# A change to a kernel

A Trainium2 kernel in raw Bass. Each change is traced through the code before it is run; then its result is given, and at the end why.

## The inputs

From the reference program:

~~~python
kernel_name = 'mk_xattn_ffn_d2_seqx_r4_78aa73'
~~~

The reference program's inputs, by name, type and shape:

~~~text
x: float32 [8, 512, 256]
ctx_512: float32 [8, 512, 128]
L0_xattn_Wq: float32 [256, 256]
L0_xattn_bq: float32 [256]
L0_xattn_Wk: float32 [128, 256]
L0_xattn_bk: float32 [256]
L0_xattn_Wv: float32 [128, 256]
L0_xattn_bv: float32 [256]
L0_xattn_Wo: float32 [256, 256]
L0_xattn_bo: float32 [256]
L0_ffn_router_w: float32 [256, 8]
L0_ffn_router_b: float32 [8]
L0_ffn_w1: float32 [8, 256, 1024]
L0_ffn_b1: float32 [8, 1024]
L0_ffn_w2: float32 [8, 1024, 256]
L0_ffn_b2: float32 [8, 256]
L1_xattn_Wq: float32 [256, 256]
L1_xattn_Wkv: float32 [512, 128]
L1_xattn_Wo: float32 [256, 256]
L1_ffn_w_gate: float32 [704, 256]
L1_ffn_w_up: float32 [704, 256]
L1_ffn_w_down: float32 [256, 704]
~~~

## The kernel

This version passes the check below. Parts that the changes do not touch are left out, as marked.

~~~python
from contextlib import ExitStack
import concourse.bass as bass
from concourse import mybir
F32 = mybir.dt.float32
F32R = mybir.dt.float32r
I32 = mybir.dt.int32
U32 = mybir.dt.uint32
ALU = mybir.AluOpType
ACT = mybir.ActivationFunctionType
AX_X = mybir.AxisListType.X
P = 128
B, S, D, C = 8, 512, 256, 128
# ... lines 13 to 16 left out
KD = D // P
# ... lines 18 to 33 left out
def reached(eng, sem, value):
    if not isinstance(value, int) or value > 0:
        eng.wait_ge(sem, value)
class Stats:
    def __init__(self, nc, ctx, tag, x_sb, shift, rstd):
        def sb(name, shape):
            return ctx.enter_context(nc.sbuf_tensor(f"{name}_{tag}", shape, F32))
        def sem(name):
            return ctx.enter_context(nc.semaphore(f"{name}_{tag}"))
# ... lines 43 to 52 left out
    def finish(self, dve):
# ... lines 54 to 59 left out
        v.tensor_scalar(self.var[:, :], self.mv[:, :, 1], EPS, None, ALU.add).then_inc(self.var_ready, 1)
# ... lines 61 to 64 left out
        chain.then(v.tensor_scalar(self.t1[:, :], self.t1[:, :], -0.5, 1.5, ALU.mult, ALU.add))
# ... lines 66 to 87 left out
class AttentionWeights:
    def __init__(self, nc, ctx, tag, weights, biases):
        def sb(name, shape, dt=F32):
            return ctx.enter_context(nc.sbuf_tensor(f"{name}_{tag}", shape, dt))
        wq_in, wk_in, wv_in, wo_in = weights
        self.nc, self.tag = nc, tag
        self.wq_hi, self.wq_lo = sb("wq_hi", [P, KD, D], F32R), sb("wq_lo", [P, KD, D], F32R)
        self.wk_hi, self.wk_lo = sb("wk_hi", [P, D], F32R), sb("wk_lo", [P, D], F32R)
        self.wv_hi, self.wv_lo = sb("wv_hi", [P, D], F32R), sb("wv_lo", [P, D], F32R)
        self.wo_hi, self.wo_lo = sb("wo_hi", [P, KD, D], F32R), sb("wo_lo", [P, KD, D], F32R)
# ... lines 98 to 107 left out
        if self.biased:
            self.bq, self.bk = sb("bq", [P, KD]), sb("bk", [P, KD])
            self.bv, self.bo = sb("bv", [P, D]), sb("bo", [P, D])
# ... lines 111 to 189 left out
    def __init__(self, slots, after=None, first=False, last=False):
        self.slots, self.n, self.at = [], {"mx": 0, "act": 0, "dve": 0}, {}
        banks = list(after.banks) if after else [None] * SIDE_BANKS
        self.bank = after.bank if after else 0
# ... lines 194 to 208 left out
def plus(before, n, times=1):
    return {k: before[k] + n[k] * times for k in n}
def attention(nc, x_sb, ident, shift, rstd, ctxT, w, tag, background=()):
# ... lines 212 to 215 left out
    with ExitStack() as ctx:
        def sb(name, shape, dt=F32):
            return ctx.enter_context(nc.sbuf_tensor(f"{name}_{tag}", shape, dt))
        def sem(name):
            return ctx.enter_context(nc.semaphore(f"{name}_{tag}"))
        q_hi, q_lo = sb("q_hi", [P, KD, S], F32R), sb("q_lo", [P, KD, S], F32R)
        k_hi, k_lo = sb("k_hi", [P, KD, S], F32R), sb("k_lo", [P, KD, S], F32R)
        z = sb("z", [P, TB, D])
        zT_hi, zT_lo = sb("zT_hi", [P, KD, S], F32R), sb("zT_lo", [P, KD, S], F32R)
        c_raw = sb("c_raw", [P, S])
        c_hi, c_lo = sb("c_hi", [P, S], F32R), sb("c_lo", [P, S], F32R)
        v_new = sb("v_new", [P, TB, D])
# ... lines 228 to 232 left out
        o = sb("o", [P, TB, D])
# ... lines 234 to 237 left out
        s_bank = [ctx.enter_context(nc.psum_tensor(f"s_bank{i}_{tag}", [P, 2, S], F32)) for i in range(2)]
        o_bank = ctx.enter_context(nc.psum_tensor(f"o_bank_{tag}", [P, S], F32))
        side_bank = [ctx.enter_context(nc.psum_tensor(f"side_bank{i}_{tag}", [P, S], F32))
# ... lines 241 to 350 left out
        def _(pool):
# ... lines 352 to 359 left out
            def low_z(count):
                low(count, zT_lo, turned[:, :, :], zT_hi, split_z)
# ... lines 362 to 365 left out
            def add_output_bias(b):
# ... lines 367 to 370 left out
                nc.gpsimd.tensor_tensor(xb, xb, bo[:, :].unsqueeze(1).broadcast_to([P, TB, D]),
                                        ALU.add).then_inc(bo_added, 1)
            low_context(0)
            low_projection(0, k_hi, k_lo, split_k)
            low_z(1)
# ... lines 376 to 378 left out
            def body(b, tasks, before, first, last):
# ... lines 380 to 387 left out
                else:
                    bv4 = bv[:, :].rearrange("p (h d) -> p h d", h=H).unsqueeze(1).broadcast_to([P, TB, H, DH])
                    made = nc.gpsimd.tensor_tensor(v_ones[:, :, :, 0:DH], v4, bv4, ALU.add)
                made.then_inc(v_ready, 1)
                if not last:
                    low_z(highs)
# ... lines 394 to 404 left out
        def _(act):
            def read(n, name, args, helper):
                act.wait_ge(full["act"], n + 1)
                i = args[0]
                if name == "V":
                    done = nc.scalar.activation(v_new[:, 2 * i:2 * i + 2, :],
                                                helper[:, :].rearrange("p (t n) -> p t n", t=2), ACT.Copy)
                elif name in ("ZT", "OZ"):
                    done = nc.scalar.activation(turned[:, i, :], helper[:, :], ACT.Copy)
                else:
                    dst, bias = (q_lo, bq) if name == "Q" else (k_lo, bk)
                    if not w.biased:
                        done = nc.scalar.activation(dst[:, i, :].bitcast(F32), helper[:, :], ACT.Copy)
                    else:
                        done = nc.scalar.activation(dst[:, i, :].bitcast(F32), helper[:, :], ACT.Identity,
                                                    bias=bias[:, i:i + 1])
                done.then_inc(free["act"], 1)
            def high_context(b):
                act.wait_ge(c_load, b * 16 + 16)
                nc.scalar.activation(c_hi[:, :], c_raw[:, :], ACT.Copy).then_inc(c_high, 1)
            def copy_group(b, g, turned_before):
                act.wait_ge(pv_done, b * 16 + 4 * g)
                act.wait_ge(full["dve"], turned_before)
                nc.scalar.activation(oT_sb[:, :], o_bank[:, :], ACT.Copy).then_inc(o_copied, 1)
            def normalise(b, t):
                nt = b * TB + t
                nc.scalar.activation(z[:, t, :], x_sb[:, bass.ds(nt, 1), :].rearrange("p a d -> p (a d)"),
                                     ACT.Identity, bias=shift[:, bass.ds(nt, 1)],
# ... lines 433 to 484 left out
        def _(dve):
            def high(name, n):
                dve.wait_ge(free["act"], n + 1)
                hi, whole = {"ZT": (zT_hi, turned), "OZ": (oz_hi, turned), "Q": (q_hi, q_lo), "K": (k_hi, k_lo)}[name]
# ... lines 489 to 496 left out
            def read(n, name, args, helper, b, groups):
# ... lines 498 to 511 left out
                else:
# ... lines 513 to 515 left out
                    done = nc.vector.tensor_tensor(xt, helper[:, :].rearrange("p (t n) -> p t n", t=2), xt, ALU.add)
# ... lines 517 to 544 left out
        def _(pe):
            def three(out, hi_w, lo_w, hi_x, lo_x, start, stop):
                nc.tensor.matmul(out, hi_w, hi_x, start=start, stop=False)
                nc.tensor.matmul(out, hi_w, lo_x, start=False, stop=False)
                return nc.tensor.matmul(out, lo_w, hi_x, start=False, stop=stop)
# ... lines 550 to 561 left out
            def fill(name, args, a, b, groups, due):
                i = args[0]
                if name == "ZT":
                    if i == 0:
                        pe.wait_ge(z_ready, b * TB + TB)
                    for t in range(TB):
                        done = nc.tensor.transpose(a[:, t * P:(t + 1) * P], z[:, t, i * P:(i + 1) * P], ident)
                elif name == "Q":
# ... lines 570 to 572 left out
                    for k in range(KD):
                        done = three(a[:, :], wq_hi[:, k, ms], wq_lo[:, k, ms], zT_hi[:, k, :], zT_lo[:, k, :],
                                     k == 0, k == KD - 1)
                elif name == "K":
# ... lines 577 to 579 left out
                    done = three(a[:, :], wk_hi[:, ms], wk_lo[:, ms], c_hi[:, :], c_lo[:, :], True, True)
                elif name == "V":
                    for j in range(2):
                        ts = slice((2 * i + j) * P, (2 * i + j + 1) * P)
                        done = three(a[:, j * D:(j + 1) * D], c_hi[:, ts], c_lo[:, ts], wv_hi[:, :], wv_lo[:, :],
                                     True, True)
                elif name == "MT":
                    pe.wait_ge(free["mx"], due)
                    done = nc.tensor.transpose(a[0:HG * TB, 0:P], mx[:, i, :], ident)
                elif name == "OT":
                    pe.wait_ge(o_copied, groups + 1)
                    for t in range(TB):
                        done = nc.tensor.transpose(a[:, t * P:(t + 1) * P], oT_sb[:, t * P:(t + 1) * P], ident)
                elif name == "OZ":
                    if i == 0:
                        pe.wait_ge(free["dve"], due)
                    for t in range(TB):
                        done = nc.tensor.transpose(a[:, t * P:(t + 1) * P], o[:, t, i * P:(i + 1) * P], ident)
                else:
                    if i == 0:
                        pe.wait_ge(split_oz, b + 1)
                    for j in range(2):
                        ts = slice((2 * i + j) * P, (2 * i + j + 1) * P)
                        for k in range(KD):
                            done = three(a[:, j * D:(j + 1) * D], oz_hi[:, k, ts], oz_lo[:, k, ts], wo_hi[:, k, :],
# ... lines 605 to 674 left out
I = 704
IK = -(-I // P)
BLOCK = 16
HALF = I // 2
# ... lines 679 to 681 left out
class Quantizer:
# ... lines 683 to 691 left out
    def steps(self, src):
# ... lines 693 to 700 left out
        yield v.tensor_tensor(self.v[:, :, :], self.v[:, :, :], self.magic[:, :, :], ALU.add)
        yield v.tensor_tensor(self.v[:, :, :], self.v[:, :, :], self.magic[:, :, :], ALU.subtract)
def fp4_weight_shapes():
    return [(f"{name}_{part}", shape) for name, shape in (("wg", [P, KD, I]), ("wu", [P, KD, I]), ("wd", [P, IK, D]))
            for part in ("hi", "lo")]
def fp4_weights(nc, ident, w_in, kept, beside):
    with ExitStack() as ctx:
        parts = [ctx.enter_context(nc.sbuf_tensor(f"w4_{name}", shape, F32R)) for name, shape in fp4_weight_shapes()]
        wg, wu, wd = parts[0:2], parts[2:4], parts[4:6]
        def sb(name, shape, dt=F32):
            return ctx.enter_context(nc.sbuf_tensor(f"w4_{name}", shape, dt))
        def sem(name):
            return ctx.enter_context(nc.semaphore(f"w4_{name}"))
        raw = [sb("raw_g", [P, IK, D]), sb("raw_u", [P, IK, D]), sb("raw_d", [P, KD, IK * P])]
        quant = Quantizer(nc, sb, "w", IK * P * KD // BLOCK)
        banks = [ctx.enter_context(nc.psum_tensor(f"w4_bank{i}", [P, 4, P], F32)) for i in range(2)]
# ... lines 717 to 741 left out
        with nc.Block() as block:
# ... lines 743 to 777 left out
            def _(pe):
                for n, (m, sources, _, _, _) in enumerate(groups):
# ... lines 780 to 782 left out
                    for j, src in enumerate(sources):
                        last = nc.tensor.transpose(banks[n % 2][:, j, :], src, ident)
                    last.then_inc(turned, 1)
            @block.scalar
            def _(act):
                for n, (_, _, hi, _, width) in enumerate(groups):
                    act.wait_ge(turned, n + 1)
                    nc.scalar.activation(hi, shaped(banks[n % 2], width, hi), ACT.Copy).then_inc(hi_made, 1)
PAIR = 2
PAIRS = NT // PAIR
def fp4_network(nc, x_sb, ident, shift, rstd, weights, w_load, out):
    with ExitStack() as ctx:
        def sb(name, shape, dt=F32):
            return ctx.enter_context(nc.sbuf_tensor(f"f4_{name}", shape, dt))
        def sem(name):
            return ctx.enter_context(nc.semaphore(f"f4_{name}"))
        wg, wu, wd = weights[0:2], weights[2:4], weights[4:6]
        z = sb("z", [P, PAIR, D])
        zq = sb("zq", [P, PAIR, D])
        zT_raw = [sb(f"zT_raw{r}", [P, KD, PAIR * P]) for r in range(2)]
        zT_hi = [sb(f"zT_hi{r}", [P, KD, PAIR * P], F32R) for r in range(2)]
        zT_lo = [sb(f"zT_lo{r}", [P, KD, PAIR * P], F32R) for r in range(2)]
# ... lines 805 to 810 left out
        x_quant = Quantizer(nc, sb, "x", PAIR * D // BLOCK)
        h_quant = [Quantizer(nc, sb, f"h{r}", PAIR * I // BLOCK) for r in range(2)]
        def bank(name, n=1):
            return ctx.enter_context(nc.psum_tensor(f"f4_{name}", [P, n, 512], F32))
        zT_bank, gate_bank, up_bank, hT_bank, down_bank = bank("zT_bank"), bank("gate_bank", 2), \
# ... lines 816 to 822 left out
        zT_lo_ready = sem("zT_lo")
# ... lines 824 to 843 left out
        def over_turns(eng, stages):
# ... lines 845 to 848 left out
            def turn(u, r):
                for what, ahead in stages:
                    if not isinstance(u, int) or 0 <= u + ahead < PAIRS:
                        what(u + ahead, (r + ahead) % 2)
            for u in range(low, begin):
                turn(u, u % 2)
            with eng.Fori(0, count) as j:
                turn(j * 2 + begin, 0)
                turn(j * 2 + (begin + 1), 1)
            for u in range(begin + 2 * count, high):
                turn(u, u % 2)
# ... lines 860 to 868 left out
        def _(pool):
            nc.gpsimd.memset(hq[:, :, I:IK * P], 0.0).then_inc(padded, 1)
            def scale_z(u, r):
                pool.wait_ge(z_rounded, u + 1)
                reached(pool, zT_full, u)
                nc.gpsimd.tensor_tensor(zq[:, :, :].rearrange("p s (n e) -> p (s n) e", e=BLOCK), x_quant.v[:, :, :],
                                        x_quant.wide(x_quant.scale), ALU.mult).then_inc(zq_ready, 1)
            def low_z(u, r):
                pool.wait_ge(zT_read, u * 2 + 2)
                nc.gpsimd.tensor_tensor(zT_lo[r][:, :, :], zT_raw[r][:, :, :], zT_hi[r][:, :, :].bitcast(F32),
                                        ALU.subtract).then_inc(zT_lo_ready, 1)
# ... lines 880 to 888 left out
            def scale_h(s):
                def of_tile(u, r):
                    pool.wait_ge(v_ready, u * PAIR + (s + 1))
                    reached(pool, hT_full, u * 2 + (s - 1))
# ... lines 893 to 904 left out
            over_turns(pool, [(scale_z, 3), (round_h(0), 0), (round_h(1), 0), (scale_h(0), 0), (scale_h(1), 0),
                              (low_z, 3), (low_h(0), 0), (low_h(1), 0)])
        @block.scalar
        def _(act):
            def normalise(u, r):
                reached(act, x_steps, u * STEPS)
                for s in range(PAIR):
                    t = u * PAIR + s
                    nc.scalar.activation(z[:, s, :], x_sb[:, bass.ds(t, 1), :].rearrange("p a d -> p (a d)"),
                                         ACT.Identity, bias=shift[:, bass.ds(t, 1)],
                                         scale=rstd[:, bass.ds(t, 1)]).then_inc(z_ready, 1)
            def high_z(u, r):
                act.wait_ge(zT_full, u + 1)
                src = zT_bank[:, 0, :].rearrange("p (k n) -> p k n", k=KD)
                reached(act, zT_lo_ready, u - 1)
                reached(act, first_done, (u - 1) * PAIR)
                nc.scalar.activation(zT_hi[r][:, :, :], src, ACT.Copy).then_inc(zT_read, 1)
                nc.scalar.activation(zT_raw[r][:, :, :], src, ACT.Copy).then_inc(zT_read, 1)
            def silu(s):
                def of_tile(u, r):
                    act.wait_ge(first_done, u * PAIR + (s + 1))
                    reached(act, h_ready, u * PAIR + s)
                    nc.scalar.activation(gated[:, :, :], gate_bank[:, :, 0:HALF], ACT.Silu).then_inc(gated_ready, 1)
                return of_tile
            def high_h(s):
                def of_tile(u, r):
                    act.wait_ge(hT_full, u * PAIR + (s + 1))
                    src = hT_bank[:, :, :].rearrange("p a b -> p (a b)")[:, 0:IK * P] \
                        .rearrange("p (k n) -> p k n", k=IK)
                    reached(act, hT_lo_ready, u * PAIR + (s - 1))
                    reached(act, second_done, u * PAIR + (s - 1))
                    nc.scalar.activation(hT_hi[s][:, :, :], src, ACT.Copy).then_inc(hT_read, 1)
                    nc.scalar.activation(hT_raw[s][:, :, :], src, ACT.Copy).then_inc(hT_read, 1)
                return of_tile
            over_turns(act, [(silu(0), 2), (high_z, 3), (high_h(0), 0), (silu(1), 2), (high_h(1), 0), (normalise, 5)])
        @block.vector
        def _(dve):
            steps_of = {}
            def x_step(k):
                def of_pair(u, r):
                    if k == 0:
                        dve.wait_ge(z_ready, u * PAIR + PAIR)
                        reached(dve, zq_ready, u)
# ... lines 948 to 952 left out
            def h_step(k):
                def of_pair(u, r):
                    if k == 0:
                        dve.wait_ge(h_ready, u * PAIR + PAIR)
                        reached(dve, hq_ready, (u - 1) * PAIR)
# ... lines 958 to 962 left out
            def product(s):
                def of_tile(u, r):
                    dve.wait_ge(gated_ready, u * PAIR + (s + 1))
                    if s == 0:
                        reached(dve, h_steps, (u - 1) * H_STEPS + FREED)
# ... lines 968 to 970 left out
            def add(u, r):
                dve.wait_ge(second_done, u * PAIR + PAIR)
                xt = x_sb[:, bass.ds(u * PAIR, PAIR), :]
                nc.vector.tensor_tensor(xt, down_bank[:, 0, :].rearrange("p (s d) -> p s d", s=PAIR), xt,
                                        ALU.add).then_inc(x_done, 1)
# ... lines 976 to 978 left out
            order += [(product(0), 2), (add, -1)]
# ... lines 980 to 983 left out
        def _(pe):
            def three(out_, hi_w, lo_w, hi_x, lo_x, start, stop):
                nc.tensor.matmul(out_, hi_w, hi_x, start=start, stop=False)
                nc.tensor.matmul(out_, hi_w, lo_x, start=False, stop=False)
                return nc.tensor.matmul(out_, lo_w, hi_x, start=False, stop=stop)
            def turn_z(u, r):
                pe.wait_ge(zq_ready, u + 1)
                reached(pe, zT_read, u * 2)
                for k in range(KD):
                    for s in range(PAIR):
                        at = (k * PAIR + s) * P
                        last = nc.tensor.transpose(zT_bank[:, 0, at:at + P], zq[:, s, k * P:(k + 1) * P], ident)
                last.then_inc(zT_full, 1)
            def first(s):
                def of_tile(u, r):
                    if s == 0:
                        pe.wait_ge(zT_lo_ready, u + 1)
                    reached(pe, h_ready, u * PAIR + s)
                    ts = slice(s * P, (s + 1) * P)
                    for bank_, (hi, lo) in ((gate_bank, wg), (up_bank, wu)):
                        for c in range(2):
                            cs = slice(c * HALF, (c + 1) * HALF)
                            for k in range(KD):
                                last = three(bank_[:, c, 0:HALF], zT_hi[r][:, k, ts], zT_lo[r][:, k, ts], hi[:, k, cs],
                                             lo[:, k, cs], k == 0, k == KD - 1)
                    last.then_inc(first_done, 1)
                return of_tile
            def turn_h(s):
                def of_tile(u, r):
                    pe.wait_ge(hq_ready, u * PAIR + (s + 1))
                    reached(pe, hT_read, u * 4 + 2 * s)
                    for k in range(IK):
                        last = nc.tensor.transpose(hT_bank[:, k // 4, (k % 4) * P:(k % 4 + 1) * P],
                                                   hq[:, s, k * P:(k + 1) * P], ident)
                    last.then_inc(hT_full, 1)
                return of_tile
            def second(s):
                def of_tile(u, r):
                    pe.wait_ge(hT_lo_ready, u * PAIR + (s + 1))
                    if s == 0:
                        reached(pe, x_done, u)
                    for k in range(IK):
                        last = three(down_bank[:, 0, s * D:(s + 1) * D], hT_hi[s][:, k, :], hT_lo[s][:, k, :],
# ... lines 1027 to 1033 left out
E, TOPK, HX = 8, 2, 1024
SLOT_TOKENS = 256
ST = SLOT_TOKENS // P
SLOT_TILES = (B * S * TOPK - E) // SLOT_TOKENS + E
SLOTS = SLOT_TILES * SLOT_TOKENS
HC = HX // P
HALF_HC = HC // 2
LAG = 4
FAR = -3.0e38
WHOLE = 2.0 ** 23
def moe_route(nc, x_sb, ident, shift, rstd, route_in, filler_done, z_rows, slot, gates, tile_expert,
              fp4_in, fp4_kept):
    router_w, router_b, before_in, expert_in, tile_in = route_in
    with ExitStack() as ctx:
        def sb(name, shape, dt=F32):
            return ctx.enter_context(nc.sbuf_tensor(f"r_{name}", shape, dt))
        def sem(name):
            return ctx.enter_context(nc.semaphore(f"r_{name}"))
        rw, rb = sb("rw", [P, KD, E]), sb("rb", [P, E])
        before = sb("before", [P, P])
# ... lines 1054 to 1056 left out
        z = sb("z", [P, NT, D])
# ... lines 1058 to 1073 left out
        zT_bank = [ctx.enter_context(nc.psum_tensor(f"r_zT_bank{i}", [P, 2, KD, P], F32)) for i in range(2)]
        logit_bank = ctx.enter_context(nc.psum_tensor("r_logit_bank", [P, NT, E], F32))
        rank_bank = ctx.enter_context(nc.psum_tensor("r_rank_bank", [P, TOPK * NT, E], F32))
        count_bank = ctx.enter_context(nc.psum_tensor("r_count_bank", [P, TOPK * NT, E], F32))
# ... lines 1078 to 1090 left out
        with nc.Block() as block:
# ... lines 1092 to 1102 left out
            def _(dve):
                v = nc.vector
                for t in range(NT):
                    v.tensor_scalar(z[:, t, :], x_sb[:, t, :], rstd[:, t:t + 1], shift[:, t:t + 1], ALU.mult,
                                    ALU.add).then_inc(z_ready, 1)
# ... lines 1108 to 1110 left out
                chain.then(v.tensor_tensor(logits[:, :, :], logit_bank[:, :, :],
                                           rb[:, :].unsqueeze(1).broadcast_to([P, NT, E]), ALU.add))
                expert_wide = expert[:, :].unsqueeze(1).broadcast_to([P, NT, E])
                for k in range(TOPK):
# ... lines 1115 to 1121 left out
                    if k == 0:
                        chain.then(v.scalar_tensor_tensor(logits[:, :, :], chosen[:, 0, :, :], FAR, logits[:, :, :],
                                                          ALU.mult, ALU.add))
# ... lines 1125 to 1131 left out
                while step < n:
                    v.tensor_copy(scan[1 - at][:, 0:step, :], scan[at][:, 0:step, :]).then_inc(chain_sem, 1)
                    chain.count += 1
                    chain.then(v.tensor_tensor(scan[1 - at][:, step:n, :], scan[at][:, step:n, :],
                                               scan[at][:, 0:n - step, :], ALU.add))
                    step, at = 2 * step, 1 - at
                chain.then(v.tensor_scalar(tiles[:, :], scan[at][:, n - 1, :], 1.0 / SLOT_TOKENS,
                                           0.5 - 0.5 / SLOT_TOKENS, ALU.mult, ALU.add))
                chain.then(v.tensor_scalar(tiles[:, :], tiles[:, :], WHOLE, None, ALU.add))
# ... lines 1141 to 1143 left out
                while step < E:
                    v.tensor_copy(ends[1 - to][:, 0:step], ends[to][:, 0:step]).then_inc(chain_sem, 1)
                    chain.count += 1
                    chain.then(v.tensor_tensor(ends[1 - to][:, step:E], ends[to][:, step:E], ends[to][:, 0:E - step],
                                               ALU.add))
                    step, to = 2 * step, 1 - to
                chain.then(v.tensor_tensor(base[:, :], ends[to][:, :], tiles[:, :], ALU.subtract))
                chain.then(v.tensor_scalar(base[:, :], base[:, :], float(SLOT_TOKENS), None, ALU.mult))
                chain.then(v.tensor_tensor(place[:, :, :], scan[at][:, :, :], counts[:, :, :], ALU.subtract))
                chain.then(v.tensor_tensor(place[:, :, :], place[:, :, :], rank_bank[:, :, :], ALU.add))
                chain.then(v.tensor_tensor(place[:, :, :], place[:, :, :],
                                           base[:, :].unsqueeze(1).broadcast_to([P, n, E]), ALU.add))
                chain.then(v.tensor_tensor(place[:, :, :], place[:, :, :],
                                           chosen[:, :, :, :].rearrange("p k t e -> p (k t) e"), ALU.mult))
                chain.then(v.tensor_reduce(slot_f[:, :], place[:, :, :], AX_X, ALU.add))
# ... lines 1159 to 1163 left out
                chain.then(v.tensor_reduce(tile_f[:, :], past[:, :, :], AX_X, ALU.add))
                v.tensor_copy(tile_expert[:, :], tile_f[0:1, :])
                dve.wait_ge(gap_exp_ready, 1)
                chain.then(v.tensor_scalar(total_exp[:, :], gap_exp[:, :], 1.0, None, ALU.add))
# ... lines 1168 to 1170 left out
            def _(act):
                for j in range(NT // 2):
                    act.wait_ge(turned, j + 1)
                    reached(act, scored, j - 1)
                    nc.scalar.activation(zT[:, j % 2, :, :, :], zT_bank[j % 2][:, :, :, :],
                                         ACT.Copy).then_inc(zT_ready, 1)
# ... lines 1177 to 1179 left out
            def _(pe):
                def turn(j):
                    pe.wait_ge(z_ready, 2 * j + 2)
                    reached(pe, zT_ready, j - 1)
                    for t in range(2):
                        for k in range(KD):
                            last = nc.tensor.transpose(zT_bank[j % 2][:, t, k, :], z[:, 2 * j + t, k * P:(k + 1) * P],
                                                       ident)
                    last.then_inc(turned, 1)
                pe.wait_ge(load, 16 * loads)
                turn(0)
                for j in range(NT // 2):
                    if j + 1 < NT // 2:
                        turn(j + 1)
                    pe.wait_ge(zT_ready, j + 1)
                    for t in range(2):
                        for k in range(KD):
                            last = nc.tensor.matmul(logit_bank[:, 2 * j + t, :], zT[:, j % 2, t, k, :], rw[:, k, :],
                                                    start=k == 0, stop=k == KD - 1)
                    last.then_inc(scored, 1)
                pe.wait_ge(ones_ready, 1)
                pe.wait_ge(chosen_ready, 1)
                columns = chosen[:, :, :, :].rearrange("p k t e -> p (k t e)")
                nc.tensor.matmul(rank_bank[:, :, :].rearrange("p c e -> p (c e)"), before[:, :], columns,
                                 start=True, stop=True)
                nc.tensor.matmul(count_bank[:, :, :].rearrange("p c e -> p (c e)"), ones[:, :], columns,
                                 start=True, stop=True).then_inc(ranked, 1)
        def scatter(pool):
            pool.wait_ge(filler_done[0], filler_done[1])
            for c in range(TOPK * NT):
                nc.gpsimd.indirect_dma_start(z_rows, bass.IndirectOffsetOnAxis(ap=slot[:, c:c + 1], axis=0),
                                             z[:, c % NT, :], None).then_inc(scattered, 16)
            pool.wait_ge(scattered, 16 * TOPK * NT)
        fp4_weights(nc, ident, fp4_in, fp4_kept, scatter)
def moe_experts(nc, ident, tile_expert, weights, z_rows, y_rows):
    w1_in, b1_in, w2_in, b2_in = weights
    with ExitStack() as ctx:
        def sb(name, shape, dt=F32):
            return ctx.enter_context(nc.sbuf_tensor(f"e_{name}", shape, dt))
        def sem(name):
            return ctx.enter_context(nc.semaphore(f"e_{name}"))
        def ring(name, shape, dt=F32, n=2):
            return [sb(f"{name}{i}", shape, dt) for i in range(n)]
        w1_raw, w2_raw = ring("w1_raw", [P, KD, HX]), ring("w2_raw", [P, HC, D])
        w1_hi, w1_lo = ring("w1_hi", [P, KD, HX], F32R), ring("w1_lo", [P, KD, HX], F32R)
        w2_hi, w2_lo = ring("w2_hi", [P, HC, D], F32R), ring("w2_lo", [P, HC, D], F32R)
# ... lines 1226 to 1238 stand in the diff
        z_load = sem("z_load")
        w1_high, w2_high = sem("w1_high"), sem("w2_high")
        w1_even, w1_odd = sem("w1_even"), sem("w1_odd")
        w2_even, w2_odd = sem("w2_even"), sem("w2_odd")
        z_turned = sem("z_turned")
        z_high, z_split = sem("z_high"), sem("z_split")
        h_full = sem("h_full")
        h_made = sem("h_made")
        h_high, h_split = sem("h_high"), sem("h_split")
        h_used = sem("h_used")
# ... lines 1249 to 1255 stand in the diff
        K1 = HX // 2
        def pieces(w1, w2, s):
            if s < PIECES:
                return w1[:, s // 2, (s % 2) * K1:(s % 2 + 1) * K1]
            s -= PIECES
            return w2[:, 2 * s:2 * s + 2, :].rearrange("p c d -> p (c d)")
        def over_tiles(eng, body):
            turns = (SLOT_TILES - AHEAD - BEGIN) // 2
            for i in range(BEGIN):
                body(i, i // 2, i % 2, i == 0, False)
            with eng.Fori(0, turns) as j:
                body(j * 2 + BEGIN, j + BEGIN // 2, 1, False, False)
                body(j * 2 + (BEGIN + 1), j + (BEGIN // 2 + 1), 0, False, False)
            for i in range(BEGIN + 2 * turns, SLOT_TILES):
                body(i, i // 2, i % 2, False, i == SLOT_TILES - 1)
        block = ctx.enter_context(nc.Block())
        @block.sync
        def _(sp):
            def expert_of(i):
                return sp.value_load(tile_expert[0:1, bass.ds(i, 1)], min_val=0, max_val=E - 1)
            def load_weights(i, r):
                e = expert_of(i)
                reached(sp, w1_even, (i - 1) * EACH)
                reached(sp, w1_odd, (i - 1) * EACH)
                sp.dma_start(w1_raw[r][:, :, :],
                             w1_in[bass.ds(e, 1)].rearrange("a (k p) n -> p (a k) n", p=P)).then_inc(w1_load[r], 16)
                reached(sp, w2_even, (i - 1) * EACH)
                reached(sp, w2_odd, (i - 1) * EACH)
                sp.dma_start(w2_raw[r][:, :, :],
                             w2_in[bass.ds(e, 1)].rearrange("a (c p) d -> p (a c) d", p=P)).then_inc(w2_load[r], 16)
            def load_biases(i, r):
                e = expert_of(i)
                reached(sp, h_made, (i - 1) * HC + 1)
                reached(sp, y_made, i - 1)
                sp.dma_start(b1[r][:, :], b1_in[bass.ds(e, 1)].rearrange("a p c -> p (a c)")).then_inc(b_load, 16)
                sp.dma_start(b2[r][:, :], b2_in[bass.ds(e, 1), :].partition_broadcast(P)
                             .rearrange("p a d -> p (a d)")).then_inc(b_load, 16)
            def load_tokens(i):
                reached(sp, z_turned, i)
                sp.dma_start(z[:, :, :], z_rows[bass.ds(i * SLOT_TOKENS, SLOT_TOKENS), :]
                             .rearrange("(t p) d -> p t d", p=P)).then_inc(z_load, 16)
            def store(i, r):
                sp.wait_ge(y_made, i + 1)
                sp.dma_start(y_rows[bass.ds(i * SLOT_TOKENS, SLOT_TOKENS), :].rearrange("(t p) d -> p t d", p=P),
# ... lines 1300 to 1304 left out
                    load_weights(i + AHEAD, r)
                if not last:
                    load_biases(i + 1, 1 - r)
                if not first:
                    store(i - 1, 1 - r)
            load_biases(0, 0)
            load_weights(0, 0)
            load_tokens(0)
            load_weights(1, 1)
            load_tokens(1)
            over_tiles(sp, body)
            store(SLOT_TILES - 1, (SLOT_TILES - 1) % 2)
            for r in range(2):
                sp.wait_ge(y_stored[r], 16 * ((SLOT_TILES + 1 - r) // 2))
        @block.gpsimd
        def _(pool):
            def low_odd(i, r, s):
                if s < PIECES:
                    pool.wait_ge(w1_high, i * PIECES + (s + 1))
                    done = w1_odd
                else:
                    if s == PIECES + 1:
                        reached(pool, h_used, (i - 1) * HC)
                    pool.wait_ge(w2_high, i * PIECES + (s - PIECES + 1))
                    done = w2_odd
                nc.gpsimd.tensor_tensor(pieces(w1_lo[r], w2_lo[r], s), pieces(w1_raw[r], w2_raw[r], s),
                                        pieces(w1_hi[r], w2_hi[r], s).bitcast(F32), ALU.subtract).then_inc(done, 1)
            def body(i, half, r, first, last):
                if not last:
                    for s in range(1, 2 * PIECES, 2):
                        low_odd(i + 1, 1 - r, s)
            for s in range(1, 2 * PIECES, 2):
                low_odd(0, 0, s)
            over_tiles(pool, body)
        @block.scalar
        def _(act):
            def high_w(i, half, r, s):
                if s == 0:
                    act.wait_ge(w1_load[r], (half + 1) * 16)
                    reached(act, h_full, (i - 1) * HC)
                elif s == PIECES:
                    act.wait_ge(w2_load[r], (half + 1) * 16)
                    reached(act, h_used, (i - 1) * HC)
                nc.scalar.activation(pieces(w1_hi[r], w2_hi[r], s), pieces(w1_raw[r], w2_raw[r], s),
# ... lines 1349 to 1368 stand in the diff
                high_w(0, 0, 0, s)
            high_z(0, 0)
            over_tiles(act, body)
        @block.vector
        def _(dve):
            def low_even(i, r, s):
                if s < PIECES:
                    dve.wait_ge(w1_high, i * PIECES + (s + 1))
                    done = w1_even
                else:
                    if s == PIECES:
                        reached(dve, h_used, (i - 1) * HC)
                    dve.wait_ge(w2_high, i * PIECES + (s - PIECES + 1))
                    done = w2_even
                nc.vector.tensor_tensor(pieces(w1_lo[r], w2_lo[r], s), pieces(w1_raw[r], w2_raw[r], s),
# ... lines 1384 to 1417 stand in the diff
            over_tiles(dve, body)
            output(SLOT_TILES - 1, (SLOT_TILES - 1) // 2, (SLOT_TILES - 1) % 2)
        @block.tensor
        def _(pe):
            def three(out, hi_w, lo_w, hi_x, lo_x, start, stop):
# ... lines 1423 to 1434 stand in the diff
                if c == 0:
# ... lines 1436 to 1442 stand in the diff
                                 zT_lo[r][:, k, :], k == 0, k == KD - 1)
                last.then_inc(h_full, 1)
            def second_product(i, r, c):
                if c == 0:
                    pe.wait_ge(w2_even, (i + 1) * EACH)
                    pe.wait_ge(w2_odd, (i + 1) * EACH)
                    reached(pe, y_made, i - 1)
                if c % 2 == 0:
# ... lines 1451 to 1469 stand in the diff
def moe_combine(nc, x_sb, shift, rstd, slot, gates, y_rows, weights):
    RING = 8
    with ExitStack() as ctx:
        got = [ctx.enter_context(nc.sbuf_tensor(f"c_got{i}", [P, D], F32)) for i in range(RING)]
        gathered = [ctx.enter_context(nc.semaphore(f"c_gathered{i}")) for i in range(RING)]
        added = ctx.enter_context(nc.semaphore("c_added"))
        stats = Stats(nc, ctx, "a1", x_sb, shift, rstd)
        weights.stage(ctx)
        order = [k * NT + t for t in range(NT) for k in range(TOPK)]
        with nc.Block() as block:
            @block.sync
            def _(sp):
                weights.load(sp)
            @block.scalar
            def _(act):
                stats.root(act)
            @block.gpsimd
            def _(pool):
                for c, column in enumerate(order):
                    reached(pool, added, c - RING + 1)
                    nc.gpsimd.indirect_dma_start(got[c % RING][:, :], None, y_rows,
                                                 bass.IndirectOffsetOnAxis(ap=slot[:, column:column + 1], axis=0)
                                                 ).then_inc(gathered[c % RING], 16)
            @block.vector
            def _(dve):
                weights.blank(nc.vector)
                weights.split(dve)
                for c, column in enumerate(order):
                    t = c // TOPK
                    dve.wait_ge(gathered[c % RING], 16 * (c // RING + 1))
                    reached(dve, added, c)
                    if c % TOPK == 0 and t > 0:
                        stats.of_tile(t - 1)
                    nc.vector.scalar_tensor_tensor(x_sb[:, t, :], got[c % RING][:, :], gates[:, column:column + 1],
                                                   x_sb[:, t, :], ALU.mult, ALU.add).then_inc(added, 1)
                dve.wait_ge(added, len(order))
                stats.of_tile(NT - 1)
                stats.finish(dve)
def cross_attention_blocks(nc, x_in, context_t, wq0, bq0, wk0, bk0, wv0, bv0, wo0, bo0, router_w, router_b,
                           w1, b1, w2, b2, wq1, wk1, wv1, wo1, w_gate, w_up, w_down, identity, before, expert,
                           slot_tile, out):
    z_rows = nc.dram_tensor("z_rows", [SLOTS, D], F32).ap()
    y_rows = nc.dram_tensor("y_rows", [SLOTS, D], F32).ap()
    fp4_kept = [nc.dram_tensor(f"kept_{name}", shape, F32).ap() for name, shape in fp4_weight_shapes()]
    with ExitStack() as ctx:
        def sb(name, shape, dt=F32):
            return ctx.enter_context(nc.sbuf_tensor(name, shape, dt))
        x_sb = sb("x_sb", [P, NT, D])
# ... lines 1518 to 1522 left out
        ident = ident_sb[:, :]
# ... lines 1524 to 1531 left out
        with ExitStack() as layer:
            weights = AttentionWeights(nc, layer, "l0", (wq0, wk0, wv0, wo0), (bq0, bk0, bv0, bo0))
            first_stage(nc, x_sb, shift, rstd, x_in, x_load, (ident, identity, ident_load), weights)
            attention(nc, x_sb, ident, shift, rstd, context_t, weights, "l0", fill)
        layernorm_stats(nc, x_sb, shift, rstd, "f0")
        with ExitStack() as layer:
# ... lines 1538 to 1540 left out
            moe_route(nc, x_sb, ident, shift, rstd, (router_w, router_b, before, expert, slot_tile),
                      (filler, 16 * fills), z_rows, slot, gates, tile_expert, (w_gate, w_up, w_down), fp4_kept)
            moe_experts(nc, ident, tile_expert, (w1, b1, w2, b2), z_rows, y_rows)
# ... lines 1544 to 1551 left out
            attention(nc, x_sb, ident, shift, rstd, context_t, weights, "l1")
        with ExitStack() as layer:
# ... lines 1554 to 1557 left out
            fp4_network(nc, x_sb, ident, shift, rstd, w4, w4_load, out)
def kernel(**inputs):
# ... lines 1560 to 1565 left out
    laid_out = {
# ... lines 1567 to 1573 left out
        "w1": a["L0_ffn_w1"], "b1": a["L0_ffn_b1"].reshape(E, HC, P).transpose(0, 2, 1),
        "w2": a["L0_ffn_w2"], "b2": a["L0_ffn_b2"],
        "wq1": a["L1_xattn_Wq"].T, "wk1": wkv[0:D].T, "wv1": wkv[D:2 * D].T, "wo1": a["L1_xattn_Wo"].T,
# ... lines 1577 to 1589 left out
    args.append(nc.dram_tensor("out_dram", (B, S, D), _mybir.dt.from_np(_np.dtype("float32")),
# ... lines 1591 to 1594 left out
~~~

## The check

Each version is built for the chip and then run in the instruction-level simulator with its race detector on. The run must end, and the outputs must be finite and agree with the reference within bounds. A version can fail by a data race, a semaphore race, a deadlock, NaN or inf, wrong values, a read of memory that it has not written, or a refusal by the build. The simulator fills memory that was never written with NaN and refuses most reads of bytes that still belong to an earlier tile. The race detector takes semaphore waits and drains, with what follows from them, as order. Queue order serves between TensorE's matmuls and transposes, except in the row-tile case below; on another engine it does not order a compute instruction's write after an earlier compute instruction's read, whatever the distance. It also counts as data races, when nothing orders them, two engines on one PSUM bank and 32-partition quadrant, reads included; two matmuls from different row tiles of one tiling mode into one bank and quadrant; and two Pool instructions in which different Q7 cores both read or both write the same 16 partitions, the cores being counted from each operand's start partition. A wait on an engine's compute instruction covers its earlier compute instructions. Most reads of SBUF or PSUM bytes last written under another tensor's name are refused, padding included.

## Change 1, to the kernel above

~~~diff
--- before.py
+++ after.py
@@ -1226,13 +1226,10 @@
         b1, b2 = ring("b1", [P, HC]), ring("b2", [P, D])
         z = sb("z", [P, ST, D])
         zT_hi, zT_lo = ring("zT_hi", [P, KD, SLOT_TOKENS], F32R), ring("zT_lo", [P, KD, SLOT_TOKENS], F32R)
-        h_raw = sb("h_raw", [P, HC, SLOT_TOKENS])
         h_hi, h_lo = sb("h_hi", [P, HC, SLOT_TOKENS], F32R), sb("h_lo", [P, HC, SLOT_TOKENS], F32R)
         y = ring("y", [P, ST, D])
-        zT_bank = ctx.enter_context(nc.psum_tensor("e_zT_bank", [P, KD, SLOT_TOKENS], F32))
-        h_bank = [ctx.enter_context(nc.psum_tensor(f"e_h_bank{i}", [P, 512], F32)) for i in range(2)]
-        y_bank = [[ctx.enter_context(nc.psum_tensor(f"e_y_bank{i}{j}", [P, 512], F32)) for j in range(ST)]
-                  for i in range(2)]
+        h_bank = [ctx.enter_context(nc.psum_tensor(f"e_h_bank{i}", [P, 2, 512], F32)) for i in range(2)]
+        y_bank = [ctx.enter_context(nc.psum_tensor(f"e_y_bank{i}", [P, ST, 512], F32)) for i in range(2)]
         w1_load = [sem(f"w1_load{r}") for r in range(2)]
         w2_load = [sem(f"w2_load{r}") for r in range(2)]
         b_load = sem("b_load")
@@ -1249,7 +1246,9 @@
         y_made = sem("y_made")
         y_stored = [sem(f"y_stored{r}") for r in range(2)]
         def h_bank_of(c):
-            return h_bank[c % 2][:, 0:SLOT_TOKENS]
+            return h_bank[c // 2 % 2][:, c % 2, 0:SLOT_TOKENS]
+        def zT_bank(r):
+            return y_bank[r][:, 0:KD, D:D + SLOT_TOKENS]
         PIECES = 4
         EACH = PIECES // 2
         BEGIN, AHEAD = 3, 2
@@ -1349,20 +1348,18 @@
                                      ACT.Copy).then_inc(w1_high if s < PIECES else w2_high, 1)
             def high_z(i, r):
                 act.wait_ge(z_turned, i + 1)
-                nc.scalar.activation(zT_hi[r][:, :, :], zT_bank[:, :, :], ACT.Copy).then_inc(z_high, 1)
+                nc.scalar.activation(zT_hi[r][:, :, :], zT_bank(r), ACT.Copy).then_inc(z_high, 1)
             def relu(i, r, c):
                 n = i * HC + c
                 if c == 0:
                     act.wait_ge(b_load, 32 * (i + 1))
                 act.wait_ge(h_full, n + 1)
-                if c % 2 == 0:
-                    reached(act, h_split, i * (HC // 2) + (c // 2 + 1 - HC // 2))
-                nc.scalar.activation(h_raw[:, c, :], h_bank_of(c), ACT.Relu, bias=b1[r][:, c:c + 1]).then_inc(h_made, 1)
+                nc.scalar.activation(h_bank_of(c), h_bank_of(c), ACT.Relu, bias=b1[r][:, c:c + 1]).then_inc(h_made, 1)
             def body(i, half, r, first, last):
                 for c in range(HC):
                     relu(i, r, c)
                     if not last:
-                        if c == 1:
+                        if c == LAG + 1:
                             high_z(i + 1, 1 - r)
                         high_w(i + 1, half + r, 1 - r, c)
             for s in range(2 * PIECES):
@@ -1384,34 +1381,34 @@
                                         pieces(w1_hi[r], w2_hi[r], s).bitcast(F32), ALU.subtract).then_inc(done, 1)
             def low_z(i, r):
                 dve.wait_ge(z_high, i + 1)
-                nc.vector.tensor_tensor(zT_lo[r][:, :, :], zT_bank[:, :, :], zT_hi[r][:, :, :].bitcast(F32),
+                nc.vector.tensor_tensor(zT_lo[r][:, :, :], zT_bank(r), zT_hi[r][:, :, :].bitcast(F32),
                                         ALU.subtract).then_inc(z_split, 1)
             def output(i, half, r):
                 dve.wait_ge(h_used, (i + 1) * HC)
                 reached(dve, y_stored[r], half * 16)
                 for j in range(ST):
-                    last = nc.vector.tensor_tensor(y[r][:, j, :], y_bank[r][j][:, 0:D], b2[r][:, :], ALU.add)
+                    last = nc.vector.tensor_tensor(y[r][:, j, :], y_bank[r][:, j, 0:D], b2[r][:, :], ALU.add)
                 last.then_inc(y_made, 1)
-            def split_h(i, m):
+            def high_h(i, m):
                 cs = slice(2 * m, 2 * m + 2)
                 dve.wait_ge(h_made, i * HC + (2 * m + 2))
                 reached(dve, h_used, i * HC + (2 * m + 2 - HC))
-                nc.vector.tensor_copy(h_hi[:, cs, :], h_raw[:, cs, :]).then_inc(h_high, 1)
+                nc.vector.tensor_copy(h_hi[:, cs, :], h_bank[m % 2][:, :, 0:SLOT_TOKENS]).then_inc(h_high, 1)
             def low_h(i, m):
                 cs = slice(2 * m, 2 * m + 2)
                 dve.wait_ge(h_high, i * (HC // 2) + (m + 1))
-                nc.vector.tensor_tensor(h_lo[:, cs, :], h_raw[:, cs, :], h_hi[:, cs, :].bitcast(F32),
+                nc.vector.tensor_tensor(h_lo[:, cs, :], h_bank[m % 2][:, :, 0:SLOT_TOKENS], h_hi[:, cs, :].bitcast(F32),
                                         ALU.subtract).then_inc(h_split, 1)
             def body(i, half, r, first, last):
                 for m in range(HC // 2):
-                    split_h(i, m)
+                    high_h(i, m)
                     if not last:
                         low_even(i + 1, 1 - r, 2 * m)
                     low_h(i, m)
-                    if not last and m == 0:
-                        low_z(i + 1, 1 - r)
                     if not first and m == 1:
                         output(i - 1, half - 1 + r, 1 - r)
+                    if not last and m == 2:
+                        low_z(i + 1, 1 - r)
             for s in range(0, 2 * PIECES, 2):
                 low_even(0, 0, s)
             low_z(0, 0)
@@ -1423,12 +1420,13 @@
                 nc.tensor.matmul(out, hi_w, hi_x, start=start, stop=False)
                 nc.tensor.matmul(out, hi_w, lo_x, start=False, stop=False)
                 return nc.tensor.matmul(out, lo_w, hi_x, start=False, stop=stop)
-            def turn(i):
+            def turn(i, r):
                 pe.wait_ge(z_load, 16 * (i + 1))
                 reached(pe, z_split, i)
+                reached(pe, y_made, i - 1)
                 for k in range(KD):
                     for t in range(ST):
-                        last = nc.tensor.transpose(zT_bank[:, k, t * P:(t + 1) * P], z[:, t, k * P:(k + 1) * P], ident)
+                        last = nc.tensor.transpose(zT_bank(r)[:, k, t * P:(t + 1) * P], z[:, t, k * P:(k + 1) * P], ident)
                 last.then_inc(z_turned, 1)
             def first_product(i, r, c):
                 n = i * HC + c
@@ -1436,7 +1434,8 @@
                     pe.wait_ge(w1_even, (i + 1) * EACH)
                     pe.wait_ge(w1_odd, (i + 1) * EACH)
                     pe.wait_ge(z_split, i + 1)
-                reached(pe, h_made, n - 1)
+                if c % 2 == 0:
+                    reached(pe, h_split, i * (HC // 2) + (c // 2 - 1))
                 cs = slice(c * P, (c + 1) * P)
                 for k in range(KD):
                     last = three(h_bank_of(c), w1_hi[r][:, k, cs], w1_lo[r][:, k, cs], zT_hi[r][:, k, :],
@@ -1451,19 +1450,19 @@
                     pe.wait_ge(h_split, i * (HC // 2) + (c // 2 + 1))
                 for j in range(ST):
                     ts = slice(j * P, (j + 1) * P)
-                    last = three(y_bank[r][j][:, 0:D], h_hi[:, c, ts], h_lo[:, c, ts], w2_hi[r][:, c, :],
+                    last = three(y_bank[r][:, j, 0:D], h_hi[:, c, ts], h_lo[:, c, ts], w2_hi[r][:, c, :],
                                  w2_lo[r][:, c, :], c == 0, c == HC - 1)
                 last.then_inc(h_used, 1)
             def body(i, half, r, first, last):
                 for c in range(HC):
                     first_product(i, r, c)
-                    if not last and c == 0:
-                        turn(i + 1)
+                    if not last and c == LAG + 1:
+                        turn(i + 1, 1 - r)
                     if c >= LAG:
                         second_product(i, r, c - LAG)
                     elif not first:
                         second_product(i - 1, 1 - r, HC - LAG + c)
-            turn(0)
+            turn(0, 0)
             over_tiles(pe, body)
             for c in range(HC - LAG, HC):
                 second_product(SLOT_TILES - 1, (SLOT_TILES - 1) % 2, c)
~~~

### Trace

1. The diff, in order.
 - Buffers: `h_raw` (8 KiB per partition) and the `e_zT_bank` tensor go. `h_bank[i]` becomes `[P, 2, 512]` and `y_bank[i]` becomes `[P, ST, 512]`.
 - `h_bank_of(c)` picks pair `c // 2 % 2`, half `c % 2`. `zT_bank(r)` is columns 256:512 of both banks of `y_bank[r]`.
 - Scalar: `high_z` reads `zT_bank(r)`. `relu` works in place in PSUM and loses its `h_split` wait. `high_z` moves from c 1 to c 5.
 - Vector: `output`, `high_h`, `low_h` and `low_z` take the new operands. `low_z` moves from m 0 to m 2, after `output`.
 - Tensor: `turn(i, r)` gains a `y_made` wait and moves from c 0 to c 5. `first_product` swaps its `h_made` wait for an `h_split` wait on even c.

2. Space and shapes. `[P, 2, 512]` in F32 is 4096 bytes, two banks, so h takes 4 and y takes 4, all 8. Could an outer PSUM tensor be alive? `fp4_network` runs under the same outer context with 1+2+2+2+1 = 8 banks going by its indexing, so nothing is held outside. `moe_route` closes its own context first. SBUF shrinks. `zT_bank(r)` is [P, 2, 256], the same as `zT_hi[r]`. Each transpose lands in one bank, at columns 256 to 511. `h_bank[m % 2][:, :, 0:SLOT_TOKENS]` is [P, 2, 256], matching `h_hi[:, cs, :]`.

3. Operand legality. `relu` reads and writes fp32 PSUM on ScalarE, and the Trainium skill's PSUM page permits 4-byte writes there. The output and input are the same elements. `low_h` and `low_z` each have one PSUM and one SBUF tensor input, which keeps the skill's limit of one PSUM tensor input per VectorE instruction.

4. Reuse of h banks. Can `first_product` overwrite a bank that Vector still reads? Tile 0: c 0 gives -1 and c 2 gives 0, neither waits, and both pairs are fresh. c 4 waits `h_split >= 1`, so `low_h(0,0)` has left pair 0. c 6 waits 2, so pair 1 is free. Tile 3: c 0 waits 11, which is `low_h(2,2)`, the last user of pair 0. c 2 waits 12, which is `low_h(2,3)`. Odd c uses the other half of a pair already released. At tile 38, c 6 waits 154 = 38*4+2, the same pattern. Closed on every trip.

5. The removed `relu` wait. It guarded `h_raw`, which is gone. Could the in-place write hit a bank under Vector's reads? `relu` waits `h_full >= n + 1`; that matmul follows the PE `h_split` wait, and Vector's `high_h` read precedes `low_h`. The chain covers both reads. The dropped PE `h_made` wait is covered too: `h_split` follows `h_high`, which follows `h_made` for both halves of the pair.

6. Bank conflicts between engines on h. `high_h` waits for `2m + 2` relus, so both halves are finished before Vector reads either. Scalar and PE then work on the other pair until `h_split` rises. Within a pair, PE may write half 1 while `relu` handles half 0, and those are separate banks.

7. The shared y/zT banks, write side. Body i calls `turn(i + 1, 1 - r)` at c 5, into the banks of tile i-1's result. `second_product(i-1, 7)` was issued at c 3 of the same queue, so that accumulation group is complete. `turn(i+1)` waits `y_made >= i`, which is `output(i-1)`. Body 0: `turn(1, 1)` waits 0, with `y_bank[1]` unused. Body 1: `turn(2, 0)` waits 1, so `output(0)` has read its bank. Body 38 makes no turn.

8. Does a transpose clear accumulation bits still needed? The skill says `first_mm` clears the whole bank's bits and not its data. The open group at c 5 belongs to tile i in `y_bank[r]`, while the turn touches `y_bank[1-r]`. Later `second_product(i+1, 0)` starts afresh in each bank, so bits left by the transposes do not add anything. Two result halves j 0 and j 1 occupy separate banks.

9. Read side. Can `second_product(i+1, 0)` write beside `high_z` or `low_z`? `first_product(i+1, 0)` waits `z_split >= i + 2`, which follows `low_z(i+1)`, itself behind `high_z(i+1)`. Both reads end first. `high_z` also cannot collide with `output(i-1)`, because `z_turned` comes behind `y_made`.

10. zT_hi/zT_lo slot reuse. `high_z(i+1)` overwrites slot 1-r, last used by PE in tile i-1 and by `low_z(i-1)`. `z_turned` covers the former in PE order, and `turn`'s wait `z_split >= i + 1` covers the latter.

11. Deadlock over the moved calls. Body i: PE c 5 needs `output(i-1)`; Vector issues it at m 1 needing `h_used >= 8i`, reached at PE c 3. PE up to there needs `h_split >= 4i`, from the previous body. Scalar at c 5 waits for the turn after `relu(5)`; Vector's m 2 needs `relu(5)`, piece 4, which Scalar makes at c 4, then `z_high`. PE c 6 needs only `low_h(i,1)`, before `output`. Vector's m 3 needs relu 7 after that. No circle.

12. DMA side of the delay. `load_tokens(k)` waits `z_turned >= k`, and the prologue issues tiles 0 and 1; `turn(0, 0)` releases the second. `output(i-1)` needs the store of tile i-3, issued by Sync's body i-2. `load_biases(i)` needs `output(i-2)`, in Vector's body i-1, while relus of body i-1 use biases already loaded. The steady-state `load_tokens` call is among the omitted lines, unchanged; the prologue's two loads fit the shown count.

13. End of run. PE finishes `second_product(38, 4..7)` with all 156 `h_split` counts available. `output(38)` waits 312 and reads `y_bank[0][:, j, 0:D]`, columns untouched by transposes. The h_hi/h_lo overwrite guard in `high_h` keeps its `h_used` wait: tile 1, m 0 waits 2.

14. Weighing. The riskiest new access is the transpose into `y_bank[1-r]` beside `output(i-1)`; `reached(pe, y_made, i - 1)` closes it, and `z_split` closes the opposite direction. The in-place relu is closed by the even-c `h_split` wait. No fault was found, so the forecast is that it passes.

Verdict before the run: it passes the check (chance of passing: 91 in 100).

### Result

The version passed the check.

## Why change 1 passed

A near version failed with a data race:

~~~text
PsumBankConflict: PSUM bank conflict (core 0): PE WRITE(e_h_bank0) and the earlier Activation WRITE(e_h_bank0) both use PSUM bank 1, partitions 0-31, and nothing orders them: the earlier instruction is Activation instruction #449 and engine PE is only synchronized with Activation instructions through #448.
Prior Instruction I-5616 : ACT Activation wait:S[e_h_full]>=1 out=[dt.float32@e_h_bank0_set:[[512, 128], [1, 256]]] in=[dt.float32@e_h_bank0_set:[[512, 128], [1, 256]], dt.float32@e_b10_set:[[8, 128], [1, 1]], 1, 0] func=ActivationFunctionType.Relu  update:S[e_h_made]++1
[cut]
~~~

From that version to this one (the hunks that bear on the fault; 10 others are left out):

~~~diff
--- before.py
+++ after.py
@@ -1229,7 +1229,6 @@
         h_hi, h_lo = sb("h_hi", [P, HC, SLOT_TOKENS], F32R), sb("h_lo", [P, HC, SLOT_TOKENS], F32R)
         y = ring("y", [P, ST, D])
-        zT_bank = ctx.enter_context(nc.psum_tensor("e_zT_bank", [P, KD, SLOT_TOKENS], F32))
-        h_bank = [ctx.enter_context(nc.psum_tensor(f"e_h_bank{i}", [P, 2, SLOT_TOKENS], F32)) for i in range(HC // 2)]
-        y_bank = [ctx.enter_context(nc.psum_tensor(f"e_y_bank{i}", [P, ST, D], F32)) for i in range(2)]
+        h_bank = [ctx.enter_context(nc.psum_tensor(f"e_h_bank{i}", [P, 2, 512], F32)) for i in range(2)]
+        y_bank = [ctx.enter_context(nc.psum_tensor(f"e_y_bank{i}", [P, ST, 512], F32)) for i in range(2)]
         w1_load = [sem(f"w1_load{r}") for r in range(2)]
         w2_load = [sem(f"w2_load{r}") for r in range(2)]
@@ -1248,5 +1247,7 @@
         y_stored = [sem(f"y_stored{r}") for r in range(2)]
         def h_bank_of(c):
-            return h_bank[c // 2][:, c % 2, :]
+            return h_bank[c // 2 % 2][:, c % 2, 0:SLOT_TOKENS]
+        def zT_bank(r):
+            return y_bank[r][:, 0:KD, D:D + SLOT_TOKENS]
         PIECES = 4
         EACH = PIECES // 2
~~~

The easiest place to break is a pair of h tiles. PE now waits only on even `c` (`reached(pe, h_split, ...)`), so `first_product(i, r, 1)` may write while Scalar runs `relu(i, r, 0)` in place. No wait orders them. The line that makes this safe is `[P, 2, 512]` for `h_bank`: with F32 each half fills 2048 bytes, one PSUM bank, and `h_bank_of` puts `c % 2` on that dimension.

The near version had `[P, 2, SLOT_TOKENS]`: 2 × 256 × 4 = 2048 bytes, so both halves shared one bank. Its message shows the Activation Relu on `e_h_bank0`, with `wait:S[e_h_full]>=1`, against a PE write in PSUM bank 1. That relu is `relu(0, 0, 0)`. The PE side is likely `first_product(0, 0, 1)`, which has no wait at odd `c`. Disjoint columns do not help: the check, and the PSUM skill page, forbid two engines on one bank and quadrant at once.

Before the change, `reached(pe, h_made, n - 1)` and alternating single banks kept PE off the relu's bank. The eight banks now in use leave none for `e_zT_bank`, so the transposes go into `y_bank`; `y_made`, `z_turned`, `z_high` and `z_split` order that sharing.

The trace in hindsight. The forecast was right. Step 6 decided it: PE may write half 1 while `relu` handles half 0, "and those are separate banks", which is exactly what the near version lacked. Step 4 closes reuse of a pair (11 and 12 at tile 3, 154 at tile 38), and steps 7 to 9 close the shared y/zT banks. Step 12 rests partly on the left-out steady-state `load_tokens` call, and step 2 reads some fp4 bank sizes from their indexing. The pass settles for the simulator the doubts about bank space, deadlock and sharing of `y_bank`; a run on a chip is not run.

To carry over. When a change to in-place PSUM work drops a wait between the halves of a pair, compute each half's byte range and check that it has its own 2 KiB bank, since separate columns of one bank still conflict between engines.
